# A change to a kernel

A Trainium2 kernel in raw Bass. Each change is traced through the code before it is run; then its result is given, and at the end why.

## The inputs

From the reference program:

~~~python
kernel_name = 'mk_lm_tower_d2_tok_ids256_r4_2b14bd'
~~~

The reference program's inputs, by name, type and shape:

~~~text
x: int32 [16, 1024]
itok_BS_0_255: int32 [16, 1024]
itok_BS_0_511: int32 [16, 1024]
itok_BS_0_127: int32 [16, 1024]
itok_BS_0_63: int32 [16, 1024]
itok_BS_0_3: int32 [16, 1024]
L0_tok_E_et: float32 [64, 16]
L0_tok_E_fc: float32 [64, 16]
L0_tok_E_sc: float32 [128, 16]
L0_tok_E_of: float32 [128, 16]
L0_tok_E_tt: float32 [64, 16]
L0_tok_E_rc: float32 [4, 16]
L0_tok_W: float32 [64, 96]
L0_tok_b: float32 [64]
L0_tok_gamma: float32 [64]
L0_tok_beta: float32 [64]
L0_attn_Wq: float32 [64, 64]
L0_attn_Wkv: float32 [128, 64]
L0_attn_Wproj: float32 [64, 64]
L0_attn_bproj: float32 [64]
L0_ffn_W1: float32 [64, 256]
L0_ffn_b1: float32 [256]
L0_ffn_Wg: float32 [256, 8]
L0_ffn_bg: float32 [8]
L0_ffn_Wd: float32 [8, 256, 64]
L0_ffn_bd: float32 [8, 64]
L1_attn_WQ: float32 [64, 512]
L1_attn_WK: float32 [64, 512]
L1_attn_WV: float32 [64, 512]
L1_attn_Wout: float32 [512, 64]
L1_attn_bout: float32 [64]
L1_ffn_hl_w: float32 [4, 16, 64]
L1_ffn_hl_b: float32 [4, 16]
L1_ffn_wq: float32 [4, 4, 16, 16]
L1_ffn_wk: float32 [4, 16, 16]
L1_ffn_wv: float32 [4, 16, 16]
L1_ffn_gate_w: float32 [4, 4, 64]
L1_ffn_gate_b: float32 [4, 4]
L1_ffn_ln_g: float32 [16]
L1_ffn_ln_b: float32 [16]
L1_ffn_fc1_w: float32 [16, 16]
L1_ffn_fc1_b: float32 [16]
L1_ffn_fc2_w: float32 [16, 16]
L1_ffn_fc2_b: float32 [16]
L1_ffn_fnorm_g: float32 [16]
L1_ffn_fnorm_b: float32 [16]
L1_ffn_fgate_w: float32 [4, 64]
~~~

## The kernel

This version passes the check below. Parts that the changes do not touch are left out, as marked.

~~~python
from contextlib import ExitStack
import numpy as np
import concourse.bass as bass
from concourse import mybir
F32 = mybir.dt.float32
BF16 = mybir.dt.bfloat16
FP16 = mybir.dt.float16
I32 = mybir.dt.int32
ACT = mybir.ActivationFunctionType
ALU = mybir.AluOpType
X = mybir.AxisListType.X
ds = bass.ds
P = 128
S = 1024
T = S // P
HALF = 512
# ... lines 17 to 19 left out
EXPERTS = 8
# ... lines 21 to 29 left out
def weight_loads(k, a):
# ... lines 31 to 52 left out
    k.wg = sb("wg", [P, 2, EXPERTS], F32)
    k.bg = sb("bg", [P, EXPERTS], F32)
    k.wd = sb("wd", [P, 2, EXPERTS, C], F32)
    k.rank = sb("rank", [P, EXPERTS], F32)
# ... lines 57 to 96 left out
    k.ranki = tmp("ranki", [P, EXPERTS], I32)
# ... lines 98 to 129 left out
    loads = [
        (k.b1[:], a["b1"].rearrange("(c p) -> p c", p=P)),
        (k.wg[:], a["Wg"].rearrange("(c p) e -> p c e", p=P)), (k.bg[:], a["bg"].partition_broadcast(P)),
# ... lines 133 to 145 left out
    loads += [(k.bd16[n * EXPERTS:(n + 1) * EXPERTS], a["bd"]) for n in range(2 * T)]
# ... lines 147 to 160 left out
        at = slice(n * D, n * D + D)
# ... lines 162 to 168 left out
        at = slice(r * C, (r + 1) * C)
# ... lines 170 to 173 left out
def constants(k, pool, mark, c):
# ... lines 175 to 200 left out
        for half in (0, C):
# ... lines 202 to 256 left out
    link(pool.iota(k.ranki[:], pattern=[[-1, EXPERTS]], base=EXPERTS, channel_multiplier=0))
# ... lines 258 to 267 left out
    for half in (0, C):
# ... lines 269 to 284 left out
def setup(k, nc, a):
    ps = k.bank
# ... lines 287 to 298 left out
    with nc.allow_non_contiguous_dma(reason="small weights, once"), nc.Block() as block:
# ... lines 300 to 358 left out
        def _(pool):
# ... lines 360 to 366 left out
            for j in range(2):
# ... lines 368 to 370 left out
                for a in range(2):
                    here = blocks[:, a]
                    signal(pool.affine_select(out=here, in_=here, pattern=[[-EXPERTS, 4], [0, C]], compare_op=ALU.is_ge,
                                              fill=0.0, base=-C * j - 4 * EXPERTS * a, channel_multiplier=1), f"low{j}{a}")
                    need(pool, f"low{j}{a}")
                    signal(pool.affine_select(out=here, in_=here, pattern=[[EXPERTS, 4], [0, C]], compare_op=ALU.is_ge,
                                              fill=0.0, base=C * j + 4 * EXPERTS * a + EXPERTS - 1, channel_multiplier=-1),
# ... lines 378 to 563 left out
L_EVENTS = ("hot", "z", "sq1", "var1", "sd1", "x", "cen2", "sq2", "var2", "sd2", "xn2", "q", "kv", "rk", "rq", "ek", "eq",
            "vx", "kf", "qf", "ctx", "cx", "num", "den", "aT", "proj", "x2", "cen3", "sq3", "var3", "sd3", "xn3",
            "hid", "gelu", "gate", "lg", "eg", "tr", "xt", "y", "y_taken", "pt", "tree", "h", "var4", "sd4", "gT", "gturn", "wsel", "wturn", "wT", "cc", "rs", "bc", "numS")
# ... lines 567 to 573 left out
def layer0(k, nc, a):
    NB = k.NB
    ps = k.bank
    PAIRS_ = NB // 2
    assert NB % 2 == 0 and NB >= 4
    with ExitStack() as ctx:
# ... lines 580 to 597 left out
        hT = sb("l0_hT", [P, 2, 2, S], F32)
        xt = sb("l0_xt", [P, 2, T, C], F32)
        lg = sb("l0_lg", [P, 2, T, EXPERTS], F32)
        eg = sb("l0_eg", [P, 2, T, EXPERTS], F32)
# ... lines 602 to 604 left out
        wsel = sb("l0_wsel", [P, 2, T, EXPERTS], F32)
        yw = sb("l0_yw", [P, 2, 2, EXPERTS, C], F32)
        ys = sb("l0_ys", [P, 2, 2, C], F32)
        hc = sb("l0_hc", [P, T, C], F32)
        s = Parts()
        s.idx_used = k.sem("l0_idx_used")
        s.d = k.sem("l0_d")
        s.clear = k.sem("l0_clear")
        E = {name: k.sem("l0_" + name) for name in L_EVENTS}
        def first(pair):
            return isinstance(pair, int) and pair == 0
        def n_norm(pair, j, stage):
            return pair * 8 + 2 * (0, 1, 3, 2)[stage] + j + 1
        def kv_of(j):
            return k.psum[:, 2 + 2 * j:4 + 2 * j].rearrange("p a (t x) -> p a t x", t=4)
        with nc.Block() as block:
            @block.sync
            def _(sp):
                with sp.Fori(0, PAIRS_ - 1) as i:
                    for j in range(2):
                        sp.wait_ge(s.idx_used, i * 2 + j + 1)
                        load_ids(k, sp, i * 2 + 2 + j, j)
                for j in range(2):
                    sp.wait_ge(s.idx_used, NB - 1 + j)
                    load_ids(k, sp, j, j)
                for j in range(2):
                    sp.wait_ge(k.ids_in[j], 96 * (PAIRS_ + 1))
            @block.gpsimd
            def _(pool):
                def sums(pair, m):
                    j, p, side = m // 4, m % 4, m % 2
                    b = pair * 2 + j
                    n = pair * 8 + m
                    y = yw[:, side]
                    passed(pool, k.seen, E["y_taken"], pair * 16 + 2 * m + 4)
                    pool.tensor_tensor(y[:, :, 0:4], y[:, :, 0:4], y[:, :, 4:8], ALU.add).then_inc(E["pt"], 1)
                    passed(pool, k.seen, E["pt"], n * 2 + 1)
                    pool.tensor_tensor(y[:, :, 0:2], y[:, :, 0:2], y[:, :, 2:4], ALU.add).then_inc(E["pt"], 1)
                    passed(pool, k.seen, E["pt"], n * 2 + 2)
                    pool.tensor_tensor(ys[:, side], y[:, :, 0], y[:, :, 1], ALU.add).then_inc(E["tree"], 1)
                    passed(pool, k.seen, E["tree"], n + 3)
                    if p == 0:
                        passed(pool, k.seen, E["xt"], b + 1)
                    pool.tensor_tensor(k.h[:, ds((b + 1) * T + 2 * p, 2)], ys[:, side], xt[:, j, 2 * p:2 * p + 2], ALU.add)\
                        .then_inc(E["h"], 1)
                def back(pair):
                    for m in range(8):
                        sums(pair, m)
                pool.memset(vx[:, :, :, C:C + 1], 1.0).then_inc(s.clear, 1)
                pool.sem_inc(E["tree"], 2)
                pool.sem_inc(E["h"], 8)
                with pool.Fori(0, PAIRS_ - 1) as i:
                    back(i)
                back(PAIRS_ - 1)
            @block.scalar
            def _(act):
                def done(event, value):
                    act.wait_ge(E[event], value)
                def squares(bank, j, needs, event, b):
                    done(needs, b + 1)
                    act.activation(sq[:, j], ps[bank], ACT.Square).then_inc(E[event], 1)
                    act.activation(cen[:, j], ps[bank], ACT.Copy).then_inc(E["cc"], 1)
                def deviation(j, needs, event, b):
                    done(needs, b + 1)
                    act.activation(sd[:, j], ps[2 + 2 * j][:, 0:HALF // 2], ACT.Sqrt, bias=k.eps_ln[:]).then_inc(E[event], 1)
                def features(b, j):
                    kv = kv_of(j)
                    done("kv", b + 1)
                    act.activation(lowk[:, j].rearrange("p (a t) c -> p a t c", a=2), kv[:, :, :, 0:C], ACT.Relu, scale=-1.0)\
                       .then_inc(E["rk"], 1)
                    if j == 0:
                        act.wait_ge(s.clear, 1)
                    act.activation(vx[:, j, :, 0:C].rearrange("p (a t) c -> p a t c", a=2), kv[:, :, :, C:P], ACT.Copy)\
                       .then_inc(E["vx"], 1)
                    done("q", b + 1)
                    act.activation(lowq[:, j], ps[j], ACT.Relu, scale=-1.0).then_inc(E["rq"], 1)
                    done("rk", b + 1)
                    act.activation(lowk[:, j], lowk[:, j], ACT.Exp, scale=-1.0).then_inc(E["ek"], 1)
                    done("rq", b + 1)
                    act.activation(lowq[:, j], lowq[:, j], ACT.Exp, scale=-1.0).then_inc(E["eq"], 1)
                def hidden(pair, j, c):
                    done("hid", pair * 4 + 2 * c + j + 1)
                    at = 6 - 2 * j
# ... lines 688 to 694 stand in the diff
                        for step in range(4):
                            if back is not None:
                                hidden(back, step % 2, step // 2)
                            if step % 2 and front is not None:
                                j = step // 2
                                squares(j, j, "z", "sq1", front * 2 + j)
                    if n == 1 and front is None:
                        gates(back)
                    for j in range(2):
                        if front is None:
                            continue
                        b = front * 2 + j
                        if n == 1:
                            deviation(j, "var1", "sd1", b)
                            if j == 0 and back is not None:
                                gates(back)
                        if n == 2:
                            squares(j, j, "cen2", "sq2", b)
                        if n == 3:
                            deviation(j, "var2", "sd2", b)
                        if n == 4:
                            features(b, j)
                        if n == 6:
                            done("num", b + 1)
                            act.activation(lowq[:, j], ps[j], ACT.Copy).then_inc(E["numS"], 1)
                        if n == 8:
                            squares(j, j, "cen3", "sq3", b)
                        if n == 9:
                            deviation(j, "var3", "sd3", b)
                    if n == 2 and back is not None:
                        done("lg", back + 1)
                        act.activation(eg[:], lg[:], ACT.Exp).then_inc(E["eg"], 1)
                    if n == 3 and back is not None:
                        done("wturn", back + 1)
                        act.activation(wT[:], ps[5][:, 0:P], ACT.Copy).then_inc(E["wT"], 1)
                        for j in range(2):
                            b = back * 2 + j
                            done("tr", b + 1)
                            done("h", b * 4 + 4)
                            act.activation(xt[:, j].rearrange("p (a t) c -> p a t c", a=2),
                                           ps[3 + 2 * j].rearrange("p (t a c) -> p a t c", t=4, a=2), ACT.Copy).then_inc(E["xt"], 1)
                for n in range(L_SLOTS):
                    slot(n, 0, None)
                with act.Fori(0, PAIRS_ - 1) as i:
                    for n in range(L_SLOTS):
                        slot(n, i + 1, i)
                for n in range(L_SLOTS):
                    slot(n, None, PAIRS_ - 1)
                done("var4", NB)
                act.activation(k.rstd[:, 0:NB * T], k.rstd[:, 0:NB * T], ACT.Sqrt, bias=k.eps_ln[:], scale=1.0 / C)\
                   .then_inc(E["sd4"], 1)
            @block.tensor
            def _(pe):
                def done(event, value):
                    pe.wait_ge(E[event], value)
                def embed(pair, j):
                    b = pair * 2 + j
                    if not first(pair):
                        done("xn3", b - 1)
                    for c in range(4):
                        done("hot", b * 4 + c + 1)
                        for r in range(3):
                            for half in range(2):
                                last = pe.matmul(ps[j][half * C:(half + 1) * C], lhsT=k.tab3[:, c, r],
                                                 rhs=onehot[:, j, c, half * HALF:(half + 1) * HALF],
                                                 start=(c == 0 and r == 0), stop=(c == 3 and r == 2), skip_group_check=True)
                    last.then_inc(E["z"], 1)
                def variance(j, needs, event, b):
                    done(needs, b + 1)
                    for x in range(2):
                        at = slice(x * HALF // 2, (x + 1) * HALF // 2)
                        last = pe.matmul(ps[2 + 2 * j][x * C:(x + 1) * C, 0:HALF // 2], lhsT=k.avg2[:, C // 2:3 * C // 2],
                                         rhs=sq[:, j, at], start=True, stop=True, skip_group_check=True)
                    last.then_inc(E[event], 1)
                def spread(pair, j, stage):
                    done("rs", n_norm(pair, j, stage))
                    for x in range(2):
                        at = slice(x * C, (x + 1) * C)
                        last = pe.matmul(ps[2 + 2 * j + x][:, 0:HALF // 2], lhsT=(k.back4 if stage == 3 else k.back2)[at],
                                         rhs=rs[at, j, 0:HALF // 2],
                                         start=True, stop=True)
                    last.then_inc(E["bc"], 1)
                def product(bank, w, rhs, needs, event, b):
                    done(needs, b + 1)
                    pe.matmul(ps[bank], lhsT=w[:], rhs=rhs, start=True, stop=True).then_inc(E[event], 1)
                def projections(pair, j):
                    b = pair * 2 + j
                    product(j, k.wq2, xn[:, j], "xn2", "q", b)
                    for t in range(4):
                        for half in range(2):
                            at = slice(half * C, (half + 1) * C)
                            last = pe.matmul(ps[2 + 2 * j + half][:, t * P:(t + 1) * P], lhsT=xn[at, j, t * P:(t + 1) * P],
                                             rhs=k.wkv2[at], start=(t == 0), stop=True, skip_group_check=True)
                    last.then_inc(E["kv"], 1)
                def context(pair, j):
                    b = pair * 2 + j
                    done("kf", b * 2 + 2)
                    done("vx", b + 1)
                    for t in range(T):
                        for half in range(2):
                            last = pe.matmul(ps[2 + 2 * j][half * C:(half + 1) * C, 0:C + 1], lhsT=kf[:, j, t], rhs=vx[:, j, t],
                                             start=(t == 0), stop=(t == T - 1), skip_group_check=True)
                    last.then_inc(E["ctx"], 1)
                def attend(pair, j):
                    b = pair * 2 + j
                    done("qf", b + 1)
                    done("cx", b + 1)
                    for x in range(2):
                        at = slice(x * HALF // 2, (x + 1) * HALF // 2)
                        last = pe.matmul(ps[3 + 2 * j][x * C:(x + 1) * C, 0:HALF // 2], lhsT=kdb[:, j], rhs=qf[:, j, at],
                                         start=True, stop=True, skip_group_check=True)
                    last.then_inc(E["den"], 1)
                    product(j, cxb[:, j], qf[:, j], "cx", "num", b)
                def hidden(pair, j, c):
                    b = pair * 2 + j
                    if c == 0:
                        done("xn3", b + 1)
                        if j == 0:
                            done("y_taken", pair * 16 + 2)
                    else:
                        done("gelu", pair * 4 + j + 1)
                    for half in range(2):
                        at = slice(half * C, (half + 1) * C)
# ... lines 818 to 831 stand in the diff
                    for t in range(4):
                        last = pe.transpose(ps[7][:, t * P:(t + 1) * P], gT[:, t * P:(t + 1) * P], k.ident[:])
                    last.then_inc(E["gturn"], 1)
                def weights_turn(pair):
                    done("wsel", pair + 1)
                    pe.transpose(ps[5][:, 0:P], wsel[:].rearrange("p j t e -> p (j t e)"), k.ident[:]).then_inc(E["wturn"], 1)
                def residual(pair):
                    done("wT", pair + 1)
                    for j in range(2):
                        pe.matmul(ps[3 + 2 * j], lhsT=wT[:], rhs=k.bias[:, j], start=True, stop=False, skip_group_check=True)
                        for t in range(4):
                            last = pe.matmul(ps[3 + 2 * j][:, t * P:(t + 1) * P], lhsT=x2[:, j, t * P:(t + 1) * P], rhs=k.ident[:],
                                             start=False, stop=True, skip_group_check=True)
                        last.then_inc(E["tr"], 1)
                def experts(pair, n):
                    j, t = n // 8, n % 8
                    if n == 0:
                        done("gT", pair + 1)
                    elif n == 1:
                        done("lg", pair + 1)
                    else:
                        done("y_taken", pair * 16 + n + 1)
                    bank = ps[6 + n % 2]
                    for c in range(2):
                        last = pe.matmul(bank, lhsT=hT[:, j, c, t * P:(t + 1) * P], rhs=k.wd[:, c].rearrange("p e c -> p (e c)"),
                                         start=(c == 0), stop=(c == 1))
                    last.then_inc(E["y"], 1)
                def slot(n, front, back):
                    if n == 0:
                        for c in range(2):
                            if back is not None:
                                for j in range(2):
                                    hidden(back, j, c)
                            if front is not None:
                                embed(front, c)
                    if n == 2 and back is not None:
                        gates_turn(back)
                    if n == 2 and front is not None:
                        for j in range(2):
                            spread(front, j, 0)
                    if n == 7 and front is not None:
                        for j in range(2):
                            spread(front, j, 3)
                    if n == 4 and front is not None:
                        for j in range(2):
# ... lines 877 to 885 stand in the diff
                                variance(j, "sq1", "var1", b)
                            if n == 2:
                                product(j, k.cen2, x[:, j], "x", "cen2", b)
                            if n == 3:
                                variance(j, "sq2", "var2", b)
                            if n == 4:
                                projections(front, j)
                            if n == 5:
                                context(front, j)
                            if n == 6:
                                attend(front, j)
                            if n == 7:
                                product(2 + 2 * j, k.wp2, aT[:, j], "aT", "proj", b)
                            if n == 8:
                                product(j, k.cen2, x2[:, j], "x2", "cen3", b)
                            if n == 9:
                                variance(j, "sq3", "var3", b)
                    for step in range(3):
                        if back is not None:
                            for tile in L_TILES[n][step:step + 1]:
                                experts(back, tile)
                                if tile == 1:
                                    weights_turn(back)
                                    residual(back)
                        if n == L_SLOTS - 1 and step < 2 and front is not None:
                            spread(front, step, 2)
                for n in range(L_SLOTS):
                    slot(n, 0, None)
                with pe.Fori(0, PAIRS_ - 1) as i:
                    for n in range(L_SLOTS):
                        slot(n, i + 1, i)
                for n in range(L_SLOTS):
                    slot(n, None, PAIRS_ - 1)
            @block.vector
            def _(dve):
                def done(event, value):
                    dve.wait_ge(E[event], value)
                def compare(pair, j):
                    b = pair * 2 + j
                    dve.wait_ge(k.ids_in[j], pair * 96 + 96)
                    if not first(pair):
                        done("z", b - 1)
                    for c in range(4):
                        ins = dve.tensor_scalar(onehot[:, j, c], k.idx[:, j, c], k.vcol[:, c:c + 1], None, ALU.is_equal)
                        ins.then_inc(E["hot"], 1)
                    done("hot", b * 4 + 4)
                    dve.sem_inc(s.idx_used, 1)
                def inverse(j, needs, b):
                    done(needs, b + 1)
                    dve.reciprocal(rs[:, j, 0:HALF // 2], sd[:, j]).then_inc(E["rs"], 1)
                def scaled(pair, j, stage, out):
                    done("cc", pair * 6 + 2 * stage + j + 1)
                    done("bc", n_norm(pair, j, stage))
                    return dve.tensor_tensor(out.rearrange("p (x n) -> p x n", x=2), cen[:, j].rearrange("p (x n) -> p x n", x=2),
                                             k.psum[:, 2 + 2 * j:4 + 2 * j, 0:HALF // 2], ALU.mult)
                def chosen(link, pair):
                    w, l = wsel[:].rearrange("p j t e -> p (j t) e"), lg[:].rearrange("p j t e -> p (j t) e")
                    done("gturn", pair + 1)
                    link(dve.tensor_tensor(lg[:].rearrange("p j (a t) e -> p (j a) t e", a=2),
                                           ps[7].rearrange("p (t q x) -> p q t x", t=4, x=32)[:, :, :, 0:EXPERTS],
                                           k.bg[:].unsqueeze(1).unsqueeze(1).to_broadcast([P, 4, 4, EXPERTS]), ALU.add))
                    link(dve.tensor_reduce(g1[:, 0], l, X, ALU.max))
                    link(dve.tensor_tensor(w, l, wide(g1[:, 0], EXPERTS), ALU.is_equal))
                    dve.tensor_tensor(l, l, wide(g1[:, 0], EXPERTS), ALU.subtract).then_inc(E["lg"], 1)
                    link(dve.tensor_tensor(w, w, rows(k.rank[:], 2 * T), ALU.mult))
                    link(dve.tensor_reduce(g1[:, 1], w, X, ALU.max))
                    link(dve.tensor_tensor(w, w, wide(g1[:, 1], EXPERTS), ALU.is_equal))
                def weighed(link, pair):
                    w, e = wsel[:].rearrange("p j t e -> p (j t) e"), eg[:].rearrange("p j t e -> p (j t) e")
                    done("eg", pair + 1)
                    link(dve.tensor_reduce(g1[:, 2], e, X, ALU.add))
                    link(dve.reciprocal(g1[:, 3], g1[:, 2]))
                    link(dve.tensor_tensor(e, e, wide(g1[:, 3], EXPERTS), ALU.mult))
                    dve.tensor_tensor(w, w, e, ALU.mult).then_inc(E["wsel"], 1)
                    done("wsel", pair + 1)
                def outputs(pair, n):
                    j, t = n // 8, n % 8
                    done("y", pair * 16 + n + 1)
                    if n % 2 == 0:
                        done("tree", pair * 8 + n // 2 + 1)
                    dve.tensor_tensor(yw[:, (n // 2) % 2, n % 2], ps[6 + n % 2].rearrange("p (e c) -> p e c", e=EXPERTS),
# ... lines 967 to 977 left out
                def slot(link, n, front, back):
                    if front is not None and n == 7:
# ... lines 980 to 986 left out
                    if front is not None and n == 4:
# ... lines 988 to 990 left out
                    for j in range(2):
                        if front is None:
# ... lines 993 to 1021 left out
                        if j == 0 and back is not None:
                            for tile in L_TILES[n][0:1]:
                                outputs(back, tile)
                    if front is not None and n == 1:
# ... lines 1026 to 1029 left out
                    if back is not None:
                        if n == 1:
                            chosen(link, back)
                        if n == 2:
                            weighed(link, back)
                        for tile in L_TILES[n][0 if front is None else 1:]:
                            if n == 9 and front is not None:
                                scaled(front, tile - 14, 2, xn3[:, tile - 14]).then_inc(E["xn3"], 1)
                            outputs(back, tile)
# ... lines 1039 to 1041 left out
                    if front is not None and n == 9:
                        compare(front + 1, 1)
                    if back is not None and n == 9:
                        for j in range(2):
                            moments(link, back, j)
# ... lines 1047 to 1112 left out
def attention1(k, nc):
    NB = k.NB
    ps = k.bank
# ... lines 1116 to 1124 left out
    with ExitStack() as ctx:
# ... lines 1126 to 1207 left out
        with nc.Block() as block:
# ... lines 1209 to 1330 left out
            def _(pe):
# ... lines 1332 to 1354 left out
                def make(i, x, kind, of, part, pair):
# ... lines 1356 to 1359 left out
                    elif kind == "q":
# ... lines 1361 to 1363 left out
                        for rhs, start in ((xh, True), (xl, False)):
                            for r in range(2):
                                last = pe.matmul(banks[0][halves(r)], lhsT=k.wa[:, h], rhs=rhs[:, bp, r * HALF:(r + 1) * HALF],
                                                 start=start, stop=not start, skip_group_check=True)
                    elif kind == "out":
                        pe.wait_ge(s.copied, i * AROUND + tg + 2)
                        for t in range(4):
                            for r in range(2):
                                last = pe.matmul(banks[r][:, t * (C + 1):(t + 1) * (C + 1)], lhsT=un[halves(r), t * P:(t + 1) * P],
                                                 rhs=k.wvo[halves(r), tg % HEADS], start=(t == 0), stop=True, skip_group_check=True)
# ... lines 1374 to 1389 left out
                def values(x, p):
                    bp = (x // HEADS) % 2
                    for kt in A_PARTS[p]:
                        for half in range(2):
                            last = pe.matmul(ps[A_SUM][halves(half)], lhsT=v[:, bp, kt, 0],
                                             rhs=prob[:, kt, half * HALF:(half + 1) * HALF],
                                             start=(kt == 0), stop=(kt == T - 1), skip_group_check=True)
                    last.then_inc(s.pv, 1)
                for half in range(2):
                    last = pe.matmul(ps[A_SUM][halves(half)], lhsT=k.ones[:, 0:C],
                                     rhs=k.ones[:, 0:1].to_broadcast([P, HALF]), start=True, stop=True,
                                     skip_group_check=True)
# ... lines 1402 to 1594 left out
def feedforward1(k, nc):
# ... lines 1596 to 1599 left out
    ps = k.bank
# ... lines 1601 to 1610 left out
    with ExitStack() as ctx:
# ... lines 1612 to 1667 left out
        res.made, res.ready, res.turned, res.copied, res.product, res.done = (k.sem("r_" + n) for n in ("made", "ready", "turned", "copied",
                                                                                           "product", "done"))
# ... lines 1670 to 1715 left out
        with nc.Block() as block:
# ... lines 1717 to 1729 left out
            def _(pool):
                def prepare_batch(b, n):
                    at = ds((b + 1) * T, T)
                    here = v[:, :, 0]
                    if n is not None:
# ... lines 1735 to 1899 left out
            def _(pe):
# ... lines 1901 to 1910 left out
                def biggest(i, x, j, of, part, heads, where):
# ... lines 1912 to 1916 left out
                    for y, (qt, k0, nk, col) in enumerate(F_PIECES[n]):
                        diagonal = k0 + nk == (qt + 1) * P
                        done = y == len(F_PIECES[n]) - 1
                        for r in heads:
                            if y == 0:
                                free(i, where, j + r)
                            last = pe.matmul(bank_of(j + r)[:, col:col + nk], lhsT=qb[halves(r), qt * P:(qt + 1) * P],
                                             rhs=kb[halves(r), k0:k0 + nk], start=(y == 0), stop=not diagonal,
                                             skip_group_check=True)
                            if done and not diagonal:
                                last.then_inc(s.max_done, 1)
                        if diagonal:
                            for r in heads:
                                pe.matmul(bank_of(j + r)[:, col + nk - P:col + nk - C], lhsT=k.id2[halves(r), 0],
                                          rhs=k.mask_q[halves(r), 0], start=False, stop=True, skip_group_check=True)
                            for r in heads:
                                last = pe.matmul(bank_of(j + r)[:, col + nk - C:col + nk], lhsT=k.id2[halves(r), 2],
                                                 rhs=k.mask_q[halves(r), 1], start=False, stop=True, skip_group_check=True)
# ... lines 1935 to 1941 left out
                def make(i, x, kind, of, part, pair):
# ... lines 1943 to 1955 left out
                    elif kind == "out":
                        pe.wait_ge(s.oc, n_oc(i * ROUND + tg, 1))
                        for t in range(T):
                            last = pe.matmul(banks[t // 4][:, (t % 4) * NOUT:(t % 4 + 1) * NOUT],
                                             lhsT=oc[:, t // 4, (t % 4) * P:(t % 4 + 1) * P],
                                             rhs=k.mgate[:, tg % 4], start=(t % 4 == 0), stop=True, skip_group_check=True)
# ... lines 1962 to 1966 left out
                    else:
# ... lines 1968 to 1972 left out
                        else:
                            for t in range(T):
                                last = pe.matmul(banks[0][:, t * C:(t + 1) * C], lhsT=xT[0:C, t * P:(t + 1) * P],
                                                 rhs=k.wvf[0:C, 0], start=(t == 0), stop=True, skip_group_check=True)
                    last.then_inc(s.made, 1)
                def score(x, u, pair):
                    half, unit = F_LIST[u]
                    kb = kf[:, (x // 2) % 2]
                    for y, (e, kt, col) in enumerate(unit):
# ... lines 1982 to 1984 left out
                        for r in range(2):
                            last = pe.matmul(ps[pair + r][:, col:col + width], lhsT=kb[halves(r), kt * P:(kt + 1) * P],
                                             rhs=qf[halves(r), x % 4, e, q0:q0 + width], start=(y == 0), stop=not diagonal,
                                             skip_group_check=True)
                        if diagonal:
                            for r in range(2):
                                pe.matmul(ps[pair + r][:, col:col + C], lhsT=k.id2[halves(r), 3],
                                          rhs=k.mask_k[halves(r), 0], start=False, stop=True, skip_group_check=True)
                            for r in range(2):
                                last = pe.matmul(ps[pair + r][:, col + C:col + P], lhsT=k.id2[halves(r), 1],
                                                 rhs=k.mask_k[halves(r), 1], start=False, stop=True, skip_group_check=True)
                    return last
                def values(x, p):
                    n2, bp = (x % 4) // 2, x // 4
                    for half, kt in F_SUMS[p]:
                        width = f_width(half, kt)
                        for e in range(2):
                            u, col = f_where(half, kt, e)
                            for r in range(2):
                                at = 32 * (2 * e + r)
                                last = pe.matmul(ps[F_SUM][at:at + 32, HALF - width:HALF], lhsT=vh[:, bp, 2 * n2 + r, kt],
                                                 rhs=prob[:, u % NPF, r, col:col + width],
                                                 start=(kt == 0), stop=((half, kt) == F_SUMS[p][-1] and p in (2, NS - 1)),
                                                 skip_group_check=True)
# ... lines 2009 to 2016 left out
                def residual_product(a):
                    pe.wait_ge(res.copied, a + 1)
                    for t in range(T):
                        last = pe.matmul(ps[2 * a][:, t * 2 * D:(t + 1) * 2 * D], lhsT=res.xT[:, a, t * P:(t + 1) * P],
                                         rhs=res.w[:, a], start=(t == 0), stop=True, skip_group_check=True)
# ... lines 2022 to 2181 left out
def finish1(k, nc, out):
    NB = k.NB
    ps = k.bank
    G = T * NH
    LOOPS = (NB - 8) // 2
    with ExitStack() as ctx:
# ... lines 2188 to 2223 left out
        with nc.Block() as block:
            @block.gpsimd
            def _(pool):
                def done(event, value):
                    if not isinstance(value, int) or value > 0:
                        passed(pool, k.seen, E[event], count(event, value))
# ... lines 2230 to 2261 left out
                def done(event, value):
                    if not isinstance(value, int) or value > 0:
                        act.wait_ge(E[event], count(event, value))
# ... lines 2265 to 2292 left out
            def _(pe):
                def done(event, value):
                    if not isinstance(value, int) or value > 0:
                        pe.wait_ge(E[event], count(event, value))
                def quarter(q):
                    return slice(q * P, (q + 1) * P)
                def step(s, r, on):
# ... lines 2300 to 2310 left out
                    if 2 in on:
                        done("h2", s - 1)
                        done("x2", s - 3)
                        for q in range(4):
                            pe.matmul(ps[4 + r][:, quarter(q)], lhsT=h2[:, r, quarter(q)], rhs=k.cen16[:],
                                      start=(q == 0), stop=True, skip_group_check=True)
                            last = pe.matmul(ps[6 + r][:, q * 32:(q + 1) * 32], lhsT=h2[:, r, quarter(q)], rhs=k.wgate[:],
                                             start=(q == 0), stop=True, skip_group_check=True)
# ... lines 2319 to 2327 left out
                def done(event, value):
                    if not isinstance(value, int) or value > 0:
                        dve.wait_ge(E[event], count(event, value))
# ... lines 2331 to 2409 left out
        k.psum = ctx.enter_context(nc.psum_tensor("psum", [P, 8, 512], F32))
        k.bank = [k.psum[:, i] for i in range(8)]
# ... lines 2412 to 2443 left out
~~~

## The check

Each version is built for the chip and then run in the instruction-level simulator with its race detector on. The run must end, and the outputs must be finite and agree with the reference within bounds. A version can fail by a data race, a semaphore race, a deadlock, NaN or inf, wrong values, a read of memory that it has not written, or a refusal by the build. The simulator fills memory that was never written with NaN and refuses most reads of bytes that still belong to an earlier tile.

## Change 1, to the kernel above

~~~diff
--- before.py
+++ after.py
@@ -688,7 +688,7 @@
                     act.activation(hT[:, j, c].rearrange("p (a n) -> p a n", a=2), k.psum[:, at:at + 2], ACT.Gelu,
                                    bias=k.b1[:, c:c + 1]).then_inc(E["gelu"], 1)
                 def gates(pair):
-                    done("gate", pair * 2 + 2)
+                    done("gate", pair + 1)
                     act.activation(gT[:], ps[6], ACT.Copy).then_inc(E["gT"], 1)
                 def slot(n, front, back):
                     if n == 0:
@@ -818,14 +818,15 @@
                         last = pe.matmul(ps[6 - 2 * j + half], lhsT=k.w1[at, c * P:(c + 1) * P], rhs=xn3[at, j],
                                          start=True, stop=True)
                     last.then_inc(E["hid"], 1)
-                def gate(pair, j):
-                    done("gelu", pair * 4 + 2 + j + 1)
+                def gate(pair):
+                    done("gelu", pair * 4 + 4)
                     for c in range(2):
-                        for half in range(2):
-                            at = 32 * (2 * j + half)
-                            last = pe.matmul(ps[6][at:at + EXPERTS], lhsT=k.wg[:, c],
-                                             rhs=hT[:, j, c, half * HALF:(half + 1) * HALF],
-                                             start=(c == 0), stop=(c == 1), skip_group_check=True)
+                        for j in range(2):
+                            for half in range(2):
+                                at = 32 * (2 * j + half)
+                                last = pe.matmul(ps[6][at:at + EXPERTS], lhsT=k.wg[:, c],
+                                                 rhs=hT[:, j, c, half * HALF:(half + 1) * HALF],
+                                                 start=(c == 0), stop=(c == 1), skip_group_check=True)
                     last.then_inc(E["gate"], 1)
                 def gates_turn(pair):
                     done("gT", pair + 1)
@@ -877,9 +878,9 @@
                             if not first(front):
                                 done("xt", front * 2 + j - 1)
                             spread(front, j, 1)
+                    if n == 1 and back is not None:
+                        gate(back)
                     for j in range(2):
-                        if n == 1 and back is not None:
-                            gate(back, j)
                         if front is not None:
                             b = front * 2 + j
                             if n == 1:
~~~

### Trace

1. The diff, in order.
 - Hunk 1 (ScalarE, `gates`): the wait on `E["gate"]` goes from `pair * 2 + 2` to `pair + 1`. It guards a read of `ps[6]` into `gT`.
 - Hunk 2 (TensorE): `gate(pair, j)` becomes `gate(pair)`. The wait on `E["gelu"]` becomes `pair * 4 + 4`, `j` becomes an inner loop under `c`, and one increment of `E["gate"]` follows eight matmuls. It touches bank 6, `hT` and `k.wg`.
 - Hunk 3 (TensorE, `slot`): the two calls inside the `j` loop become one call in front of it. This shifts their place relative to `variance(j, "sq1", ...)`, which writes banks 2 and 4.

2. Counts of `E["gate"]`. The old code gave two increments per pair, one per `j`. The new code gives one, on the last matmul (c=1, j=1, half=1).
 - Pair 0: the semaphore goes 0 to 1, and ScalarE waits for 1.
 - Middle trip, i=1: back is 1, it goes 1 to 2, and the wait is 2.
 - Last: `slot(n, None, PAIRS_ - 1)` reaches PAIRS_, and the wait is PAIRS_.
 The prologue has back None, so there is neither an increment nor a wait. No other printed line waits on the event or increments it; parts of the VectorE block are left out and show neither way. Only TensorE increments it, so each value comes from one instruction.

3. Does that one increment cover all eight matmuls? The TensorE page of the Trainium skill states that matmuls start and complete in program order, so the last one finishing means the seven before it have finished. The increment is attached to the matmul itself. The read of `ps[6]` by `gates` is therefore behind all writes for both `j`.

4. Is `hT` complete for all reads? ScalarE's slot 0 calls `hidden(back, step % 2, step // 2)`, so the order (j,c) is (0,0), (1,0), (0,1), (1,1). The gelu values for pair 0 are 1, 2, 3, 4. The old waits were 3 for j=0 and 4 for j=1. The new wait is 4 for everything, which for pair 1 is 8. The new loop reads `hT[:, 1, c]` in its first c round, and value 4 already covers (1,0) and (1,1). This wait is stronger than the old one for j=0.

5. Accumulation in bank 6. The new order is:
 - c=0: at = 0, 32, 64, 96, each with start True.
 - c=1: at = 0, 32, 64, 96, each with start False and stop True.
 Could a start for at=96 wipe the open group at at=0? An output of 8 partitions touches one quadrant. The PSUM page of the Trainium skill says a first matmul clears bits over the bank times the quadrants written, and that groups in different quadrants of one bank are independent. The four outputs lie in four quadrants, so each c=1 matmul still finds its own bits set and adds. Four groups are open where two were, and all carry `skip_group_check=True`. All use K=128, so the row-tile hazard between TensorE writes does not arise.

6. Shapes. `k.wg[:, c]` is [128, 8] F32; `hT[:, j, c, half * HALF:...]` is [128, 512] F32; the output is 8 partitions of 512 fp32, one whole bank. The expressions are the old ones with the loop variable moved. Start partitions 0, 32, 64 and 96 are legal column tiles.

7. Who else holds bank 6 when gate writes it? `hidden` for j=0 puts its halves into banks 6 and 7, and j=1 into banks 4 and 5. Bank 6 is read by the gelu of j=0, c=1, value 3, which 4 covers. Expert outputs in bank 6 for the previous pair were cleared by `done("y_taken", pair * 16 + 2)` before `hidden`, unchanged. Experts of this pair, tile 0, wait for `gT`, which follows the ScalarE copy. No bank conflict opens.

8. The partitions that gate does not write (8 to 31 of each quadrant): `act.activation(gT[:], ps[6], ACT.Copy)` reads all 128. They hold the last `hidden` output for j=0, half=0, which writes the whole bank with 128 columns of w1. They are written and finite, and the reordering does not change that content.

9. Does moving both gates ahead of `variance(0)` make a cycle? TensorE at slot 1 now waits for gelu 4 before var1 of j=0. ScalarE reaches gelu 4 in slot 0, at step 3. In front of it stands `squares(0, ...)` at step 1, needing `z` from `embed(front, 0)`, which TensorE issued in slot 0 between the c=0 and c=1 hidden calls. The hidden calls at steps 2 and 3 need `hid` of c=1, also from TensorE's slot 0. None needs var1. `embed` needs `hot`, from VectorE's compare, whose printed waits before `hot` are the ids and an earlier `z`, and, after the first pair, it needs an earlier `xn3`. So gelu 4 comes without any help from slot 1.

10. The reverse side: ScalarE in slot 1 runs `deviation(0, "var1", ...)`, then `gates(back)`, then `deviation(1, ...)`. TensorE runs gate, variance(0), variance(1). ScalarE's first wait needs variance(0), which needs sq1 from slot 0's squares; then gate, already done; then variance(1). TensorE waits on nothing from ScalarE's slot 1 before these, so no cycle forms. In the epilogue front is None: `gates` runs first and needs only gate.

11. Did the old interleaving protect bank 4? `variance(1)` writes bank 4, which the gelu of j=1, c=1 reads. The old gate(1) waited for gelu 4 immediately before. The new gate waits for 4 before both variances, so the protection stays. `variance(0)` writes bank 2, which hidden does not use.

12. WAR on `hT` and `gT`. ScalarE rewrites `hT` for the next pair only after TensorE's next `hid`, which follows the gate reads in TensorE order. `gT` is written once gate is met; its old reader, `gates_turn` of the previous pair, precedes this gate on TensorE, whose matmuls complete in order. The gate increment therefore still orders that write.

13. Weighing. Wait values match the single increment, the gelu wait is as strong as both old ones together, and the regrouping keeps quadrants apart. The riskiest new access is the interleaving of four open groups in `ps[6]`, closed by `at = 32 * (2 * j + half)`. The residual doubt is a waiter on `gate` among the left-out VectorE lines. The forecast is a pass.

Verdict before the run: it passes the check (chance of passing: 95 in 100).

### Result

The version passed the check. It also gave the right result on a Trainium2 chip.

## Why change 1 passed

A near version failed with a data race:

~~~text
PsumBankConflict: PSUM bank conflict (core 0): PE WRITE(psum) and the earlier Activation READ(psum) both use PSUM bank 6, partitions 0-31, and nothing orders them: the earlier instruction is Activation instruction #110 and engine PE is only synchronized with Activation instructions through #107.
Prior Instruction I-1238 : ACT Activation wait:S[l0_hid]>=R[Activation_tmp_1235] out=[dt.float32@l0_hT_set+1024:[[4096, 128], [1, 1024]]] in=[dt.float32@psum_set+3072:[[4096, 128], [1, 1024]], dt.float32@b1_set+1:[[2, 128], [1, 1]], 1, 0] func=ActivationFunctionType.Gelu  update:S[l0_gelu]++1
[cut]
~~~

From that version to this one:

~~~diff
--- before.py
+++ after.py
@@ -820,6 +820,6 @@
                     last.then_inc(E["hid"], 1)
                 def gate(pair):
+                    done("gelu", pair * 4 + 4)
                     for c in range(2):
-                        done("gelu", pair * 4 + 2 * c + 2)
                         for j in range(2):
                             for half in range(2):
~~~

The easiest place to break is the first gate matmul into bank 6. `hidden` on TensorE writes `ps[6 - 2 * j + half]`, so for j=0 it fills banks 6 and 7, and ScalarE's Gelu reads them through `k.psum[:, at:at + 2]`. ScalarE's order gives gelu counts 1 (j=0, c=0), 2 (j=1, c=0), 3 (j=0, c=1) and 4 (j=1, c=1). The last Gelu read of bank 6 is therefore count 3. Gate, even its c=0 round, overwrites `ps[6]` and so needs at least 3. `done("gelu", pair * 4 + 4)` before both rounds gives 4, which also covers every `hT` read.

The near version waited `pair * 4 + 2 * c + 2`: only 2 at c=0. That is enough for the `hT` inputs, but not for the bank. Its message names an Activation reading from element 3072 of psum, which is 6 × 512, so bank 6, for 1024 columns. It writes `l0_hT` at 1024 with the bias at `b1` offset 1, so j=0, c=1: count 3. PE was synchronized through #107 only, the read was #110.

The deciding rule, that a PSUM bank and quadrant read by one engine must be ordered before another's write, comes from the PSUM page of the Trainium skill and the message. The counts come from the code. The original `gate(pair, 0)` waited for 3, just enough.

The trace in hindsight. The forecast was right. Steps 4 and 7 decided it: step 7 says bank 6 "is read by the gelu of j=0, c=1, value 3, which 4 covers", exactly the read in the near version's message. Step 13 does misplace the main risk: it picks "the interleaving of four open groups in `ps[6]`", while the near version, with that same interleaving, failed on the Gelu read of bank 6. The result settles step 13's doubt about another waiter on `gate` in the left-out VectorE lines as far as the check goes. The separate chip run, with a right result, agrees with step 5's quadrant argument.

To carry over. When a matmul reuses a PSUM bank that another engine still drains, count the wait for that bank's last reader as well as for the matmul's inputs; here the inputs of the c=0 round needed gelu 2 but the bank needed gelu 3.
